# A change to a kernel

A Trainium2 kernel in Tile. Each change is traced through the code before it is run; then its result is given, and at the end why.

## The kernel

This version passes the check below.

~~~python
from contextlib import ExitStack
import concourse.bass as bass
import concourse.tile as tile
from concourse import mybir
from concourse.masks import make_identity
from concourse._compat import with_exitstack
F32 = mybir.dt.float32
F32R = mybir.dt.float32r
BF16 = mybir.dt.bfloat16
U16 = mybir.dt.uint16
I32 = mybir.dt.int32
AF = mybir.ActivationFunctionType
ALU = mybir.AluOpType
AX = mybir.AxisListType
P = 128
HALF = 512
EPS = 1e-5
@with_exitstack
def general_path(
    ctx: ExitStack,
    tc: tile.TileContext,
    x: bass.AP,
    adj: bass.AP,
    nodemask: bass.AP,
    g_weight: bass.AP,
    g_w_ih: bass.AP,
    g_w_hh: bass.AP,
    g_b_ih: bass.AP,
    g_b_hh: bass.AP,
    c_w: bass.AP,
    c_b: bass.AP,
    c_gamma: bass.AP,
    c_beta: bass.AP,
    out: bass.AP,
):
    nc = tc.nc
    B, N, C = x.shape
    L = g_weight.shape[0]
    NB = N // P
    NH = N // HALF
    BH = HALF // P
    assert C == P
    const = ctx.enter_context(tc.tile_pool(name="const", bufs=1))
    adjp = ctx.enter_context(tc.tile_pool(name="adjp", bufs=10))
    work = ctx.enter_context(tc.tile_pool(name="work", bufs=2))
    small = ctx.enter_context(tc.tile_pool(name="small", bufs=2))
    dram = ctx.enter_context(tc.tile_pool(name="dram", bufs=1, space=bass.MemoryType.DRAM))
    ps_m = ctx.enter_context(tc.tile_pool(name="ps_m", bufs=1, space=bass.MemoryType.PSUM))
    ps_t = ctx.enter_context(tc.tile_pool(name="ps_t", bufs=2, space=bass.MemoryType.PSUM))
    def acc(tag, name):
        return ps_m.tile([P, HALF], F32, tag=tag, name=name)
    def tmp(name):
        return ps_t.tile([P, HALF], F32, tag="tmp", name=name)
    adjT_d = [dram.tile([N, N], F32, tag=f"adjT{b}", name=f"adjT_d{b}") for b in range(B)]
    xmid_d = [dram.tile([N, C], F32, tag=f"xmid{b}", name=f"xmid_d{b}") for b in range(B)]
    def load_x(b):
        xt = work.tile([P, NB, C], F32, tag="x", name=f"x{b}")
        nc.sync.dma_start(xt, x[b].rearrange("(k p) c -> p k c", p=P))
        return xt
    def load_rows(src, name):
        ts = []
        for j in range(NB):
            t = adjp.tile([P, N], F32, tag="adj", name=f"{name}_{j}")
            nc.sync.dma_start(t, src[j * P : (j + 1) * P, :])
            ts.append(t)
        return ts
    ident = const.tile([P, P], F32, tag="ident", name="ident")
    make_identity(nc, ident)
    eps_t = const.tile([P, 1], F32, tag="eps", name="eps_t")
    nc.vector.memset(eps_t, EPS)
    x0 = load_x(0)
    w_g = const.tile([P, L, C], F32, tag="w_g", name="w_g")
    nc.sync.dma_start(w_g, g_weight.rearrange("l c d -> c l d"))
    w_c = const.tile([P, L, C], F32, tag="w_c", name="w_c")
    w_ihT = const.tile([P, L, 3 * C], F32, tag="w_ihT", name="w_ihT")
    w_hhT = const.tile([P, L, 3 * C], F32, tag="w_hhT", name="w_hhT")
    maskT = const.tile([P, B * NB], F32, tag="maskT", name="maskT")
    NV = 2 * 3 * L + 3 * L
    vecs = const.tile([P, NV], F32, tag="vecs", name="vecs")
    brz = const.tile([P, 3 * L], F32, tag="brz", name="brz")
    with tc.tile_pool(name="prep", bufs=2) as prep:
        for src, dst in ((g_w_hh, w_hhT), (g_w_ih, w_ihT)):
            for i in range(L):
                wn = prep.tile([P, 3, C], F32, tag="wn", name="wn")
                nc.scalar.dma_start(wn, src[i].rearrange("(g p) c -> p g c", p=P))
                pt = tmp("pt_w")
                for g in range(3):
                    nc.tensor.transpose(pt[:, g * P : (g + 1) * P], wn[:, g, :], ident)
                nc.vector.tensor_copy(dst[:, i, :], pt[:, : 3 * P])
        vn = prep.tile([NV, C], F32, tag="vn", name="vn")
        r0 = 0
        for src in (g_b_ih, g_b_hh):
            nc.scalar.dma_start(vn[r0 : r0 + 3 * L, :], src.rearrange("l (g c) -> (l g) c", c=C))
            r0 += 3 * L
        for src in (c_b, c_gamma, c_beta):
            nc.scalar.dma_start(vn[r0 : r0 + L, :], src)
            r0 += L
        pt = tmp("pt_v")
        nc.tensor.transpose(pt[:, :NV], vn, ident[:NV, :NV])
        nc.vector.tensor_copy(vecs, pt[:, :NV])
        nc.vector.tensor_add(brz, vecs[:, : 3 * L], vecs[:, 3 * L : 6 * L])
        mn = prep.tile([P, P], F32, tag="mn", name="mn")
        nc.scalar.dma_start(mn, nodemask.rearrange("b (k p) -> (b k) p", p=P))
        pt = tmp("pt_m")
        nc.tensor.transpose(pt[:, :P], mn, ident)
        nc.vector.tensor_copy(maskT, pt[:, : B * NB])
    nc.scalar.dma_start(w_c, c_w.rearrange("l c d -> c l d"))
    def b_in(i):
        return vecs[:, 3 * i + 2 : 3 * i + 3]
    def b_hn(i):
        return vecs[:, 3 * L + 3 * i + 2 : 3 * L + 3 * i + 3]
    def cvec(kind, i):
        o = 6 * L + kind * L + i
        return vecs[:, o : o + 1]
    feat_pool = ctx.enter_context(tc.tile_pool(name="feat", bufs=1))
    feat = [feat_pool.tile([P, N], F32, tag=f"f{b}", name=f"feat{b}") for b in range(B)]
    def norm_transposed(xt, name):
        stats = small.tile([P, NB, 6], F32, tag="ln_st", name=f"st_{name}")
        mv = small.tile([P, NB, 2], F32, tag="ln_mv", name=f"mv_{name}")
        for k in range(NB):
            nc.vector.bn_stats(stats[:, k, :], xt[:, k, :])
            nc.vector.bn_aggr(mv[:, k, :], stats[:, k, :])
        rs = small.tile([P, NB], F32, tag="ln_rs", name=f"rs_{name}")
        nc.scalar.activation(rs, mv[:, :, 1], AF.Sqrt, bias=eps_t)
        nc.vector.reciprocal(rs, rs)
        y = work.tile([P, NB, C], F32, tag="y", name=f"y_{name}", bufs=1)
        hT = work.tile([P, N], F32, tag="h", name=f"h_{name}", bufs=4)
        for hf in range(NH):
            pt = tmp(f"pt_{name}_{hf}")
            for q in range(BH):
                k = hf * BH + q
                nc.vector.tensor_scalar(
                    y[:, k, :], xt[:, k, :], mv[:, k, 0:1], rs[:, k : k + 1], ALU.subtract, ALU.mult
                )
                nc.tensor.transpose(pt[:, q * P : (q + 1) * P], y[:, k, :], ident)
            nc.scalar.activation(hT[:, hf * HALF : (hf + 1) * HALF], pt, AF.Relu)
        return hT
    def features_times(w, hT, hw, g, name):
        pt = tmp(f"hw_{name}_{g}")
        for q in range(BH):
            j = g * BH + q
            nc.tensor.matmul(pt[:, q * P : (q + 1) * P], hT[:, j * P : (j + 1) * P], w, start=True, stop=True)
        nc.vector.tensor_copy(hw[:, g * HALF : (g + 1) * HALF], pt)
    def aggregate(pm, hw, rows, g):
        for q in range(BH):
            j = g * BH + q
            for hf in range(NH):
                nc.tensor.matmul(
                    pm[hf],
                    hw[:, j * P : (j + 1) * P],
                    rows[j][:, hf * HALF : (hf + 1) * HALF],
                    start=(j == 0),
                    stop=(j == NB - 1),
                )
    def transpose_rows(b, rows, m):
        t = work.tile([P, N], F32, tag="adjT", name=f"adjT{b}_{m}", bufs=NB)
        for hf in range(NH):
            pt = tmp(f"pt_adj{b}_{m}_{hf}")
            for q in range(BH):
                nc.tensor.transpose(
                    pt[:, q * P : (q + 1) * P], rows[hf * BH + q][:, m * P : (m + 1) * P], ident
                )
            nc.scalar.copy(t[:, hf * HALF : (hf + 1) * HALF], pt)
        nc.scalar.dma_start(adjT_d[b][m * P : (m + 1) * P, :], t)
        return t
    def gru_layer(b, i, hT, rows, rowsT):
        nm = f"{b}_{i}"
        hw = work.tile([P, N], F32, tag="hw", name=f"ghw{nm}")
        pm = [acc(f"m{hf}", f"pm{nm}_{hf}") for hf in range(NH)]
        for g in range(NH):
            features_times(w_g[:, i, :], hT, hw, g, f"g{nm}")
            if i > 0:
                upto = -(-NB * ((i - 1) * NH + g + 1) // ((L - 1) * NH))
                while len(rowsT) < upto:
                    rowsT.append(transpose_rows(b, rows, len(rowsT)))
            aggregate(pm, hw, rows, g)
        new = work.tile([P, N], F32, tag="h", name=f"h{nm}", bufs=4)
        for hf in range(NH):
            cols = slice(hf * HALF, (hf + 1) * HALF)
            hin = hT[:, cols]
            m = work.tile([P, HALF], F32, tag="m", name=f"m{nm}_{hf}")
            nc.scalar.copy(m, pm[hf])
            pr, pz, phn, pxn = (acc(t, f"{t}{nm}_{hf}") for t in ("g_r", "g_z", "g_hn", "g_xn"))
            def part(po, wT, g, rhs, start, stop):
                nc.tensor.matmul(po, wT[:, i, g * C : (g + 1) * C], rhs, start=start, stop=stop)
            part(pr, w_hhT, 0, hin, True, False)
            part(pz, w_hhT, 1, hin, True, False)
            part(phn, w_hhT, 2, hin, True, True)
            part(pr, w_ihT, 0, m, False, True)
            part(pxn, w_ihT, 2, m, True, True)
            part(pz, w_ihT, 1, m, False, True)
            r = work.tile([P, HALF], F32, tag="r", name=f"r{nm}_{hf}")
            z = work.tile([P, HALF], F32, tag="z", name=f"z{nm}_{hf}")
            nc.scalar.activation(r, pr, AF.Sigmoid, bias=brz[:, 3 * i : 3 * i + 1])
            nc.vector.scalar_tensor_tensor(r, phn, b_hn(i), r, ALU.add, ALU.mult)
            nc.vector.tensor_add(r, pxn, r)
            nc.scalar.activation(z, pz, AF.Sigmoid, bias=brz[:, 3 * i + 1 : 3 * i + 2])
            nc.scalar.activation(r, r, AF.Tanh, bias=b_in(i))
            ho = new[:, cols]
            nc.vector.tensor_sub(ho, hin, r)
            nc.vector.tensor_mul(ho, ho, z)
            nc.vector.tensor_add(ho, ho, r)
        return new
    def conv_layer(b, i, hT, rows, stats, tags):
        hw = work.tile([P, N], F32, tag="hw", name=f"chw{b}_{i}")
        pm = [acc(t, f"pc{b}_{i}_{t}") for t in tags]
        for g in range(NH):
            features_times(w_c[:, i, :], hT, hw, g, f"c{b}_{i}")
        for g in range(NH):
            aggregate(pm, hw, rows, g)
        for hf in range(NH):
            dst = feat[b][:, hf * HALF : (hf + 1) * HALF]
            nc.scalar.activation(dst, pm[hf], AF.Relu, bias=cvec(0, i))
            nc.vector.bn_stats(stats[:, b * NH + hf, :], dst)
    def tail_norm(b, xt, hT):
        for hf in range(NH):
            pt = tmp(f"pt_x{b}_{hf}")
            for q in range(BH):
                k = hf * BH + q
                nc.tensor.transpose(pt[:, q * P : (q + 1) * P], hT[:, k * P : (k + 1) * P], ident)
            for q in range(BH):
                k = hf * BH + q
                nc.vector.scalar_tensor_tensor(
                    xt[:, k, :],
                    pt[:, q * P : (q + 1) * P],
                    maskT[:, b * NB + k : b * NB + k + 1],
                    xt[:, k, :],
                    ALU.mult,
                    ALU.add,
                )
        nc.gpsimd.dma_start(xmid_d[b].rearrange("(k p) c -> p k c", p=P), xt)
        return norm_transposed(xt, f"mid{b}")
    stats = small.tile([P, B * NH, 6], F32, tag="bn_st", name="stats0")
    xt = x0
    hT = norm_transposed(xt, "in0")
    behind = None
    for b in range(B):
        rows = load_rows(adj[b], f"adj{b}")
        rowsT = []
        hT = gru_layer(b, 0, hT, rows, rowsT)
        if behind is not None:
            conv_layer(b - 1, 0, *behind, stats, ("m0", "m1"))
        hT = gru_layer(b, 1, hT, rows, rowsT)
        if b + 1 < B:
            xt_next = load_x(b + 1)
            hT_next = norm_transposed(xt_next, f"in{b + 1}")
        for i in range(2, L):
            hT = gru_layer(b, i, hT, rows, rowsT)
        cT = tail_norm(b, xt, hT)
        behind = (cT, rowsT)
        if b + 1 < B:
            xt, hT = xt_next, hT_next
    conv_layer(B - 1, 0, *behind, stats, ("m0", "m1"))
    def affine(i, stats):
        mv = small.tile([P, 2], F32, tag="bn_mv", name=f"bn_mv{i}")
        nc.vector.bn_aggr(mv, stats.rearrange("p k s -> p (k s)"))
        sc = small.tile([P, 1], F32, tag="bn_sc", name=f"bn_sc{i}")
        sh = small.tile([P, 1], F32, tag="bn_sh", name=f"bn_sh{i}")
        nc.scalar.activation(sc, mv[:, 1:2], AF.Sqrt, bias=eps_t)
        nc.vector.reciprocal(sc, sc)
        nc.vector.tensor_mul(sc, sc, cvec(1, i))
        nc.vector.tensor_mul(sh, mv[:, 0:1], sc)
        nc.vector.tensor_sub(sh, cvec(2, i), sh)
        return sc, sh
    def normalized(b, i, sc, sh):
        hT = work.tile([P, N], F32, tag="h", name=f"bn{b}_{i}", bufs=4)
        nc.scalar.activation(hT, feat[b], AF.Identity, bias=sh, scale=sc)
        return hT
    sc, sh = affine(0, stats)
    for i in range(1, L):
        stats = small.tile([P, B * NH, 6], F32, tag="bn_st", name=f"stats{i}")
        for b in range(B):
            rows = load_rows(adjT_d[b], f"adjTl{b}_{i}")
            hT = normalized(b, i, sc, sh)
            conv_layer(b, i, hT, rows, stats, ("m0", "m1") if b % 2 == 0 else ("g_r", "g_z"))
        sc, sh = affine(i, stats)
    for b in range(B):
        xt = work.tile([P, NB, C], F32, tag="x", name=f"xo{b}")
        nc.sync.dma_start(xt, xmid_d[b].rearrange("(k p) c -> p k c", p=P))
        hT = normalized(b, L, sc, sh)
        for hf in range(NH):
            pt = tmp(f"pt_o{b}_{hf}")
            for q in range(BH):
                k = hf * BH + q
                nc.tensor.transpose(pt[:, q * P : (q + 1) * P], hT[:, k * P : (k + 1) * P], ident)
            xh = xt[:, hf * BH : (hf + 1) * BH, :].rearrange("p k c -> p (k c)")
            nc.vector.tensor_add(xh, pt, xh)
        nc.gpsimd.dma_start(out[b].rearrange("(k p) c -> p k c", p=P), xt)
@with_exitstack
def exact_path(
    ctx: ExitStack,
    tc: tile.TileContext,
    flag_i,
    x: bass.AP,
    adj: bass.AP,
    nodemask: bass.AP,
    g_weight: bass.AP,
    g_w_ih: bass.AP,
    g_w_hh: bass.AP,
    g_b_ih: bass.AP,
    g_b_hh: bass.AP,
    c_w: bass.AP,
    c_b: bass.AP,
    c_gamma: bass.AP,
    c_beta: bass.AP,
    out: bass.AP,
):
    nc = tc.nc
    B, N, C = x.shape
    L = g_weight.shape[0]
    NB = N // P
    NH = N // HALF
    BH = HALF // P
    assert C == P
    const = ctx.enter_context(tc.tile_pool(name="const", bufs=1))
    small = ctx.enter_context(tc.tile_pool(name="small", bufs=2))
    dram = ctx.enter_context(tc.tile_pool(name="dram", bufs=1, space=bass.MemoryType.DRAM))
    ps_m = ctx.enter_context(tc.tile_pool(name="ps_m", bufs=1, space=bass.MemoryType.PSUM))
    ps_t = ctx.enter_context(tc.tile_pool(name="ps_t", bufs=2, space=bass.MemoryType.PSUM))
    def acc(tag, name):
        return ps_m.tile([P, HALF], F32, tag=tag, name=name)
    def tmp(name):
        return ps_t.tile([P, HALF], F32, tag="tmp", name=name)
    adjT_d = [dram.tile([P, NB, N], BF16, tag=f"adjT{b}", name=f"adjT_d{b}") for b in range(B)]
    xmid_d = [dram.tile([N, C], F32, tag=f"xmid{b}", name=f"xmid_d{b}") for b in range(B)]
    hmid_d = [dram.tile([P, N], F32, tag=f"hmid{b}", name=f"hmid_d{b}") for b in range(B)]
    ident = const.tile([P, P], F32, tag="ident", name="ident")
    make_identity(nc, ident)
    eps_t = const.tile([P, 1], F32, tag="eps", name="eps_t")
    nc.vector.memset(eps_t, EPS)
    ones = const.tile([P, 1], F32, tag="ones", name="ones")
    nc.vector.memset(ones, 1.0)
    low = const.tile([P, B * NB], F32, tag="low", name="low")
    w_c = const.tile([P, L, C], F32, tag="w_c", name="w_c")
    w_mT = const.tile([P, L, 3 * C], F32, tag="w_mT", name="w_mT")
    w_hhT = const.tile([P, L, 3 * C], F32, tag="w_hhT", name="w_hhT")
    maskT = const.tile([P, B * NB], F32, tag="maskT", name="maskT")
    NV = 2 * 3 * L + 3 * L
    vecs = const.tile([P, NV], F32, tag="vecs", name="vecs")
    brz = const.tile([P, 3 * L], F32, tag="brz", name="brz")
    def b_in(i):
        return vecs[:, 3 * i + 2 : 3 * i + 3]
    def b_hn(i):
        return vecs[:, 3 * L + 3 * i + 2 : 3 * L + 3 * i + 3]
    def cvec(kind, i):
        o = 6 * L + kind * L + i
        return vecs[:, o : o + 1]
    def load_weights(prep):
        w_g = prep.tile([P, L, C], F32, tag="w_g", name="w_g", bufs=1)
        nc.sync.dma_start(w_g, g_weight.rearrange("l c d -> c l d"))
        for src in (g_w_hh, g_w_ih):
            for i in range(L):
                wn = prep.tile([P, 3, C], F32, tag="wn", name="wn")
                nc.scalar.dma_start(wn, src[i].rearrange("(g p) c -> p g c", p=P))
                pt = tmp("pt_w")
                for g in range(3):
                    nc.tensor.transpose(pt[:, g * P : (g + 1) * P], wn[:, g, :], ident)
                if src is g_w_hh:
                    nc.vector.tensor_copy(w_hhT[:, i, :], pt[:, : 3 * P])
                    continue
                w_ihT = prep.tile([P, 3 * C], F32, tag="w_ihT", name="w_ihT", bufs=1)
                nc.vector.tensor_copy(w_ihT, pt[:, : 3 * P])
                pg = tmp("pt_g")
                nc.tensor.transpose(pg[:, :P], w_g[:, i, :], ident)
                w_gT = prep.tile([P, P], F32, tag="w_gT", name="w_gT", bufs=1)
                nc.vector.tensor_copy(w_gT, pg[:, :P])
                pw = tmp("pt_wm")
                nc.tensor.matmul(pw[:, : 3 * P], w_gT, w_ihT, start=True, stop=True)
                nc.vector.tensor_copy(w_mT[:, i, :], pw[:, : 3 * P])
        vn = prep.tile([NV, C], F32, tag="vn", name="vn", bufs=1)
        r0 = 0
        for src in (g_b_ih, g_b_hh):
            nc.scalar.dma_start(vn[r0 : r0 + 3 * L, :], src.rearrange("l (g c) -> (l g) c", c=C))
            r0 += 3 * L
        for src in (c_b, c_gamma, c_beta):
            nc.scalar.dma_start(vn[r0 : r0 + L, :], src)
            r0 += L
        pt = tmp("pt_v")
        nc.tensor.transpose(pt[:, :NV], vn, ident[:NV, :NV])
        nc.vector.tensor_copy(vecs, pt[:, :NV])
        nc.vector.tensor_add(brz, vecs[:, : 3 * L], vecs[:, 3 * L : 6 * L])
        mn = prep.tile([P, P], F32, tag="mn", name="mn", bufs=1)
        nc.scalar.dma_start(mn, nodemask.rearrange("b (k p) -> (b k) p", p=P))
        pt = tmp("pt_m")
        nc.tensor.transpose(pt[:, :P], mn, ident)
        nc.vector.tensor_copy(maskT, pt[:, : B * NB])
        nc.scalar.dma_start(w_c, c_w.rearrange("l c d -> c l d"))
    def features_times(work, w, hT, hw, g, name):
        pt = tmp(f"hw_{name}_{g}")
        for q in range(BH):
            j = g * BH + q
            src = hT[:, j * P : (j + 1) * P]
            if w is None:
                nc.tensor.transpose(pt[:, q * P : (q + 1) * P], src, ident)
            else:
                nc.tensor.matmul(pt[:, q * P : (q + 1) * P], src, w, start=True, stop=True)
        cols = slice(g * HALF, (g + 1) * HALF)
        nc.scalar.copy(hw[0][:, cols], pt)
        nc.vector.tensor_sub(hw[1][:, cols], pt, hw[0][:, cols].bitcast(F32))
    def aggregate(pm, hw, rows, g):
        for q in range(BH):
            j = g * BH + q
            for s in range(2):
                for hf in range(NH):
                    nc.tensor.matmul(
                        pm[hf],
                        hw[s][:, j * P : (j + 1) * P],
                        rows[j][:, hf * HALF : (hf + 1) * HALF],
                        start=(j == 0 and s == 0),
                        stop=(j == NB - 1 and s == 1),
                    )
    with ExitStack() as st:
        rowp = st.enter_context(tc.tile_pool(name="rowp", bufs=18))
        work = st.enter_context(tc.tile_pool(name="work", bufs=2))
        rawd = st.enter_context(tc.tile_pool(name="rawd", bufs=2, space=bass.MemoryType.DRAM))
        def load_x(b):
            xt = work.tile([P, NB, C], F32, tag="x", name=f"x{b}", bufs=4)
            nc.scalar.dma_start(xt, x[b].rearrange("(k p) c -> p k c", p=P))
            return xt
        cast, raws = {}, {}
        def load_rows_first(b):
            ts = []
            for j in range(NB):
                f = work.tile([P, N], F32, tag="h", name=f"first{b}_{j}", bufs=7)
                nc.sync.dma_start(f, adj[b][j * P : (j + 1) * P, :])
                t = rowp.tile([P, N], F32R, tag="row", name=f"row{b}_{j}")
                if j % 2 == 0:
                    nc.scalar.copy(t, f)
                else:
                    nc.gpsimd.tensor_copy(t, f)
                look(b, f, j)
                ts.append(t)
            transpose_rows(b, ts)
            return ts
        def copy_rows(b):
            raws[b] = rawd.tile([N, N], F32, tag="raw", name=f"raw{b}")
            with tc.issue_after(cast[b - 2].ins):
                for j in range(NB):
                    nc.gpsimd.dma_start(raws[b][j * P : (j + 1) * P, :], adj[b][j * P : (j + 1) * P, :])
        def load_rows(b):
            ts = []
            for j in range(NB):
                t = rowp.tile([P, N], F32R, tag="row", name=f"row{b}_{j}")
                nc.sync.dma_start(t.bitcast(F32), raws[b][j * P : (j + 1) * P, :])
                ts.append(t)
            transpose_rows(b, ts)
            return ts
        def look(b, row, j):
            lows = row.bitcast(U16).rearrange("p (n t) -> p n t", t=2)[:, :, 0]
            k = b * NB + j
            nc.vector.tensor_reduce(low[:, k : k + 1], lows, axis=AX.X, op=ALU.max)
        def transpose_rows(b, rows):
            adjT = work.tile([P, NB, N], BF16, tag="adjT", name=f"adjT{b}", bufs=1)
            for j in range(NB):
                t = work.tile([P, N], BF16, tag="half", name=f"half{b}_{j}", bufs=4)
                cast[b] = nc.gpsimd.tensor_copy(t, rows[j].bitcast(F32))
                nc.sync.dma_start_transpose(adjT[:, :, j * P : (j + 1) * P], t)
            nc.gpsimd.dma_start(adjT_d[b], adjT)
        def norm(xt, y, name):
            stats = small.tile([P, NB, 6], F32, tag="ln_st", name=f"st_{name}")
            mv = small.tile([P, NB, 2], F32, tag="ln_mv", name=f"mv_{name}")
            for k in range(NB):
                nc.vector.bn_stats(stats[:, k, :], xt[:, k, :])
                nc.vector.bn_aggr(mv[:, k, :], stats[:, k, :])
            rs = small.tile([P, NB], F32, tag="ln_rs", name=f"rs_{name}")
            nc.scalar.activation(rs, mv[:, :, 1], AF.Sqrt, bias=eps_t)
            nc.vector.reciprocal(rs, rs)
            ms = small.tile([P, NB], F32, tag="ln_ms", name=f"ms_{name}")
            nc.vector.scalar_tensor_tensor(ms, mv[:, :, 0], -1.0, rs, ALU.mult, ALU.mult)
            for k in range(NB):
                nc.scalar.activation(
                    y[:, k * P : (k + 1) * P], xt[:, k, :], AF.Relu, bias=ms[:, k : k + 1], scale=rs[:, k : k + 1]
                )
        def turn(y, name):
            hT = work.tile([P, N], F32, tag="h", name=f"h_{name}", bufs=7)
            for hf in range(NH):
                pt = tmp(f"pt_{name}_{hf}")
                for q in range(BH):
                    k = hf * BH + q
                    nc.tensor.transpose(pt[:, q * P : (q + 1) * P], y[:, k * P : (k + 1) * P], ident)
                nc.scalar.copy(hT[:, hf * HALF : (hf + 1) * HALF], pt)
            return hT
        def tail_norm(b, xt, hT):
            for hf in range(NH):
                pt = tmp(f"pt_x{b}_{hf}")
                for q in range(BH):
                    k = hf * BH + q
                    nc.tensor.transpose(pt[:, q * P : (q + 1) * P], hT[:, k * P : (k + 1) * P], ident)
                for q in range(BH):
                    k = hf * BH + q
                    nc.vector.scalar_tensor_tensor(
                        xt[:, k, :],
                        pt[:, q * P : (q + 1) * P],
                        maskT[:, b * NB + k : b * NB + k + 1],
                        xt[:, k, :],
                        ALU.mult,
                        ALU.add,
                    )
            y = work.tile([P, N], F32, tag="h", name=f"y_mid{b}", bufs=7)
            norm(xt, y, f"mid{b}")
            nc.scalar.dma_start(xmid_d[b].rearrange("(k p) c -> p k c", p=P), xt)
            return b, y
        def tail_turn(b, y):
            nc.scalar.dma_start(hmid_d[b], turn(y, f"mid{b}"))
        class Stream:
            def __init__(self, first):
                self.b, self.i, self.tag = first, 0, "AB"[first % 2]
                self.done = None
                self.prepare(first, first_x[first])
                self.prepare_turn()
                self.take(load_rows_first)
                self.looks = NB
            def prepare(self, b, xt):
                y = work.tile([P, N], F32, tag=f"y{self.tag}", name=f"y_in{b}", bufs=1)
                norm(xt, y, f"in{b}")
                self.ready = b, xt, y
            def prepare_turn(self):
                b, xt, y = self.ready
                self.ready = xt, y, turn(y, f"in{b}")
            def take(self, load=load_rows):
                self.xt, self.y, self.hT = self.ready
                self.rows = load(self.b)
                self.looks = 0
                if self.b + 2 < B:
                    copy_rows(self.b + 2)
            def split_step(self):
                nm = f"{self.b}_{self.i}"
                self.hw = [
                    work.tile([P, N], F32R, tag=f"hw{self.tag}{s}", name=f"ghw{s}_{nm}", bufs=1) for s in range(2)
                ]
                for g in range(NH):
                    if self.i > 0:
                        features_times(work, None, self.hT, self.hw, g, f"g{nm}")
                        continue
                    hi, lo, y = (t[:, g * HALF : (g + 1) * HALF] for t in (*self.hw, self.y))
                    nc.scalar.copy(hi, y)
                    nc.vector.tensor_sub(lo, y, hi.bitcast(F32))
            def agg_step(self, g):
                if g == 0:
                    self.pm = [acc(f"m{hf}", f"pm{self.b}_{self.i}_{hf}") for hf in range(NH)]
                aggregate(self.pm, self.hw, self.rows, g)
                if g == NH - 1:
                    self.m = []
                    for hf in range(NH):
                        m = work.tile([P, HALF], F32, tag="m", name=f"m{self.b}_{self.i}_{hf}", bufs=4)
                        nc.scalar.copy(m, self.pm[hf])
                        self.m.append(m)
            def gate_step(self, hf):
                i, nm = self.i, f"{self.b}_{self.i}_{hf}"
                if hf == 0:
                    self.new = work.tile([P, N], F32, tag="h", name=f"h{nm}", bufs=7)
                cols = slice(hf * HALF, (hf + 1) * HALF)
                hin, m = self.hT[:, cols], self.m[hf]
                pr, pz, phn, pxn = (acc(t, f"{t}{nm}") for t in ("g_r", "g_z", "g_hn", "g_xn"))
                def part(po, wT, g, rhs, start, stop):
                    nc.tensor.matmul(po, wT[:, i, g * C : (g + 1) * C], rhs, start=start, stop=stop)
                part(pr, w_hhT, 0, hin, True, False)
                part(pr, w_mT, 0, m, False, True)
                part(phn, w_hhT, 2, hin, True, True)
                part(pxn, w_mT, 2, m, True, True)
                part(pz, w_hhT, 1, hin, True, False)
                part(pz, w_mT, 1, m, False, True)
                r = work.tile([P, HALF], F32, tag="r", name=f"r{nm}")
                z = work.tile([P, HALF], F32, tag="z", name=f"z{nm}")
                nc.scalar.activation(r, pr, AF.Sigmoid, bias=brz[:, 3 * i : 3 * i + 1])
                nc.vector.scalar_tensor_tensor(r, phn, b_hn(i), r, ALU.add, ALU.mult)
                nc.vector.tensor_add(r, pxn, r)
                nc.scalar.activation(r, r, AF.Tanh, bias=b_in(i))
                nc.scalar.activation(z, pz, AF.Sigmoid, bias=brz[:, 3 * i + 1 : 3 * i + 2])
                ho = self.new[:, cols]
                nc.vector.tensor_sub(ho, hin, r)
                nc.vector.tensor_mul(ho, ho, z)
                last = nc.vector.tensor_add(ho, ho, r)
                if i == 0:
                    self.seen = last
                if hf == NH - 1:
                    self.hT = self.new
                    self.i += 1
            def behind(self):
                if self.done:
                    tail_turn(*self.done)
                    self.done = None
            def ahead(self):
                if self.b + 2 >= B:
                    return
                if self.i == 1:
                    self.next_x = load_x(self.b + 2)
                if self.i == 2:
                    self.prepare(self.b + 2, self.next_x)
                if self.i == 3:
                    self.prepare_turn()
            def finish(self):
                if self.i == L:
                    self.done = tail_norm(self.b, self.xt, self.hT)
                    self.b, self.i = self.b + 2, 0
                    if self.b < B:
                        self.take()
            def look_on(self):
                if self.i == 0 or self.looks == NB:
                    return
                with tc.issue_after(self.seen.ins):
                    for _ in range(3):
                        if self.looks < NB:
                            look(self.b, self.rows[self.looks], self.looks)
                            self.looks += 1
        first_x = [load_x(b) for b in range(2)]
        with tc.tile_pool(name="prep", bufs=3) as prep:
            load_weights(prep)
        sa, sb = Stream(0), Stream(1)
        def half_step(one, two, first=False):
            if one.i > 0:
                one.split_step()
            if not first:
                two.gate_step(0)
                two.gate_step(1)
            if one.i == 0:
                one.split_step()
            one.agg_step(0)
            one.behind()
            if not first:
                two.ahead()
            one.look_on()
            one.agg_step(1)
            if not first:
                two.finish()
        for s in range(B // 2 * L):
            half_step(sa, sb, s == 0)
            half_step(sb, sa)
        sb.gate_step(0)
        sa.behind()
        sb.gate_step(1)
        sb.finish()
        sb.behind()
    worst = small.tile([P, 1], F32, tag="worst", name="worst")
    nc.vector.tensor_reduce(worst, low, axis=AX.X, op=ALU.max)
    pt = tmp("pt_flag")
    nc.tensor.matmul(pt[:1, :1], worst, ones, start=True, stop=True)
    nc.vector.tensor_copy(flag_i, pt[:1, :1])
    feat_pool = ctx.enter_context(tc.tile_pool(name="feat", bufs=1))
    adjp = ctx.enter_context(tc.tile_pool(name="adjp", bufs=12))
    work = ctx.enter_context(tc.tile_pool(name="work2", bufs=2))
    feat = [feat_pool.tile([P, N], F32, tag=f"f{b}", name=f"feat{b}") for b in range(B)]
    def load_adjT(b, i):
        ts = []
        for j in range(NB):
            t = adjp.tile([P, N], BF16, tag="packed", name=f"packed{b}_{i}_{j}")
            nc.sync.dma_start(t, adjT_d[b][:, j, :])
            r = adjp.tile([P, N], F32R, tag="wide", name=f"wide{b}_{i}_{j}")
            if j % 3 == 1:
                nc.scalar.copy(r, t)
            else:
                nc.vector.tensor_copy(r, t)
            ts.append(r)
        return ts
    def affine(i, stats):
        mv = small.tile([P, 2], F32, tag="bn_mv", name=f"bn_mv{i}")
        nc.vector.bn_aggr(mv, stats.rearrange("p k s -> p (k s)"))
        sc = small.tile([P, 1], F32, tag="bn_sc", name=f"bn_sc{i}")
        sh = small.tile([P, 1], F32, tag="bn_sh", name=f"bn_sh{i}")
        nc.scalar.activation(sc, mv[:, 1:2], AF.Sqrt, bias=eps_t)
        nc.vector.reciprocal(sc, sc)
        nc.vector.tensor_mul(sc, sc, cvec(1, i))
        nc.vector.tensor_mul(sh, mv[:, 0:1], sc)
        nc.vector.tensor_sub(sh, cvec(2, i), sh)
        return sc, sh
    def conv_input(b, i, aff):
        hT = work.tile([P, N], F32, tag="h", name=f"bn{b}_{i}")
        if i == 0:
            nc.sync.dma_start(hT, hmid_d[b])
        else:
            nc.scalar.activation(hT, feat[b], AF.Identity, bias=aff[1], scale=aff[0])
        return hT
    def conv_hw(b, i, hT):
        hw = [work.tile([P, N], F32R, tag=f"hw{s}", name=f"chw{s}_{b}_{i}") for s in range(2)]
        for g in range(NH):
            features_times(work, w_c[:, i, :], hT, hw, g, f"c{b}_{i}")
        return hw
    def conv_out(b, i, hw, rows, stats):
        pm = [acc(t, f"pc{b}_{i}_{t}") for t in (("m0", "m1") if b % 2 == 0 else ("g_r", "g_z"))]
        for g in range(NH):
            aggregate(pm, hw, rows, g)
        for hf in range(NH):
            dst = feat[b][:, hf * HALF : (hf + 1) * HALF]
            nc.scalar.activation(dst, pm[hf], AF.Relu, bias=cvec(0, i))
            nc.vector.bn_stats(stats[:, b * NH + hf, :], dst)
    aff = None
    for i in range(L):
        stats = small.tile([P, B * NH, 6], F32, tag="bn_st", name=f"stats{i}")
        hw = conv_hw(0, i, conv_input(0, i, aff))
        for b in range(B):
            rows = load_adjT(b, i)
            hw_next = conv_hw(b + 1, i, conv_input(b + 1, i, aff)) if b + 1 < B else None
            conv_out(b, i, hw, rows, stats)
            hw = hw_next
        aff = affine(i, stats)
    for b in range(B):
        xt = work.tile([P, NB, C], F32, tag="x", name=f"xo{b}", bufs=4)
        nc.sync.dma_start(xt, xmid_d[b].rearrange("(k p) c -> p k c", p=P))
        hT = conv_input(b, L, aff)
        for hf in range(NH):
            pt = tmp(f"pt_o{b}_{hf}")
            for q in range(BH):
                k = hf * BH + q
                nc.tensor.transpose(pt[:, q * P : (q + 1) * P], hT[:, k * P : (k + 1) * P], ident)
            xh = xt[:, hf * BH : (hf + 1) * BH, :].rearrange("p k c -> p (k c)")
            nc.vector.tensor_add(xh, pt, xh)
        nc.gpsimd.dma_start(out[b].rearrange("(k p) c -> p k c", p=P), xt)
@with_exitstack
def kernel_body(ctx: ExitStack, tc: tile.TileContext, *args):
    nc = tc.nc
    flagp = ctx.enter_context(tc.tile_pool(name="flagp", bufs=1))
    flag_i = flagp.tile([1, 1], I32, tag="flag", name="flag_i")
    exact_path(tc, flag_i, *args)
    inexact = nc.values_load(flag_i, min_val=0, max_val=1 << 24)
    with tc.If(inexact > 0):
        general_path(tc, *args)
_INS = [
    "x",
    "adj",
    "nodemask",
    "L0_gnn_weight",
    "L0_gnn_w_ih",
    "L0_gnn_w_hh",
    "L0_gnn_b_ih",
    "L0_gnn_b_hh",
    "L1_gnn_W",
    "L1_gnn_b",
    "L1_gnn_gamma",
    "L1_gnn_beta",
]
_OUTS = [((16, 1024, 128), "float32")]
def kernel(**inputs):
    import numpy as _np
    import concourse.bacc as _bacc
    import concourse.tile as _tile
    from concourse import mybir as _mybir
    from concourse.bass_utils import run_bass_kernel_spmd as _run
    nc = _bacc.Bacc("TRN2", target_bir_lowering=False, num_devices=1)
    arrays, args = {}, []
    for name in _INS:
        a = _np.ascontiguousarray(inputs[name])
        arrays[f"in_{name}_dram"] = a
        args.append(nc.dram_tensor(f"in_{name}_dram", a.shape, _mybir.dt.from_np(a.dtype), kind="ExternalInput").ap())
    for i, (shape, dtype) in enumerate(_OUTS):
        dt = _mybir.dt.from_np(_np.dtype(dtype))
        args.append(nc.dram_tensor(f"out_{i}_dram", shape, dt, kind="ExternalOutput").ap())
    with _tile.TileContext(nc) as tc:
        kernel_body(tc, *args)
    r = _run(nc, [arrays], core_ids=[0])
    got = tuple(r.results[0][f"out_{i}_dram"] for i in range(len(_OUTS)))
    return got[0]
~~~

## The check

Each version is built for the chip and then run in the instruction-level simulator with its race detector on. The run must end, and the outputs must be finite and agree with the reference within bounds. A version can fail by a data race, a semaphore race, a deadlock, NaN or inf, wrong values, a read of memory that it has not written, or a refusal by the build. The simulator fills memory that was never written with NaN and refuses most reads of bytes that still belong to an earlier tile. Tile gives a tile its slot at its first write; tiles of one tag take their slots in the order in which the code first writes them, while other ready work may be reordered; a deadlock over slots is found when the kernel is built.

## Change 1, to the kernel above

~~~diff
--- before.py
+++ after.py
@@ -413,11 +413,11 @@
         rowp = st.enter_context(tc.tile_pool(name="rowp", bufs=18))
         work = st.enter_context(tc.tile_pool(name="work", bufs=2))
         rawd = st.enter_context(tc.tile_pool(name="rawd", bufs=2, space=bass.MemoryType.DRAM))
-        def load_x(b):
+        def load_x(b, eng):
             xt = work.tile([P, NB, C], F32, tag="x", name=f"x{b}", bufs=4)
-            nc.scalar.dma_start(xt, x[b].rearrange("(k p) c -> p k c", p=P))
+            eng.dma_start(xt, x[b].rearrange("(k p) c -> p k c", p=P))
             return xt
-        cast, raws = {}, {}
+        raws = {}
         def load_rows_first(b):
             ts = []
             for j in range(NB):
@@ -430,32 +430,26 @@
                     nc.gpsimd.tensor_copy(t, f)
                 look(b, f, j)
                 ts.append(t)
-            transpose_rows(b, ts)
             return ts
         def copy_rows(b):
             raws[b] = rawd.tile([N, N], F32, tag="raw", name=f"raw{b}")
-            with tc.issue_after(cast[b - 2].ins):
-                for j in range(NB):
-                    nc.gpsimd.dma_start(raws[b][j * P : (j + 1) * P, :], adj[b][j * P : (j + 1) * P, :])
+            for j in range(NB):
+                nc.gpsimd.dma_start(raws[b][j * P : (j + 1) * P, :], adj[b][j * P : (j + 1) * P, :])
         def load_rows(b):
             ts = []
             for j in range(NB):
                 t = rowp.tile([P, N], F32R, tag="row", name=f"row{b}_{j}")
                 nc.sync.dma_start(t.bitcast(F32), raws[b][j * P : (j + 1) * P, :])
                 ts.append(t)
-            transpose_rows(b, ts)
             return ts
         def look(b, row, j):
             lows = row.bitcast(U16).rearrange("p (n t) -> p n t", t=2)[:, :, 0]
             k = b * NB + j
             nc.vector.tensor_reduce(low[:, k : k + 1], lows, axis=AX.X, op=ALU.max)
-        def transpose_rows(b, rows):
-            adjT = work.tile([P, NB, N], BF16, tag="adjT", name=f"adjT{b}", bufs=1)
-            for j in range(NB):
-                t = work.tile([P, N], BF16, tag="half", name=f"half{b}_{j}", bufs=4)
-                cast[b] = nc.gpsimd.tensor_copy(t, rows[j].bitcast(F32))
-                nc.sync.dma_start_transpose(adjT[:, :, j * P : (j + 1) * P], t)
-            nc.gpsimd.dma_start(adjT_d[b], adjT)
+        def transpose_rows(b, row, j, adjT):
+            t = work.tile([P, N], BF16, tag="half", name=f"half{b}_{j}", bufs=4)
+            nc.gpsimd.tensor_copy(t, row.bitcast(F32))
+            nc.sync.dma_start_transpose(adjT[:, :, j * P : (j + 1) * P], t)
         def norm(xt, y, name):
             stats = small.tile([P, NB, 6], F32, tag="ln_st", name=f"st_{name}")
             mv = small.tile([P, NB, 2], F32, tag="ln_mv", name=f"mv_{name}")
@@ -498,10 +492,10 @@
                     )
             y = work.tile([P, N], F32, tag="h", name=f"y_mid{b}", bufs=7)
             norm(xt, y, f"mid{b}")
-            nc.scalar.dma_start(xmid_d[b].rearrange("(k p) c -> p k c", p=P), xt)
+            nc.gpsimd.dma_start(xmid_d[b].rearrange("(k p) c -> p k c", p=P), xt)
             return b, y
         def tail_turn(b, y):
-            nc.scalar.dma_start(hmid_d[b], turn(y, f"mid{b}"))
+            nc.gpsimd.dma_start(hmid_d[b], turn(y, f"mid{b}"))
         class Stream:
             def __init__(self, first):
                 self.b, self.i, self.tag = first, 0, "AB"[first % 2]
@@ -509,7 +503,7 @@
                 self.prepare(first, first_x[first])
                 self.prepare_turn()
                 self.take(load_rows_first)
-                self.looks = NB
+                self.looked = True
             def prepare(self, b, xt):
                 y = work.tile([P, N], F32, tag=f"y{self.tag}", name=f"y_in{b}", bufs=1)
                 norm(xt, y, f"in{b}")
@@ -520,9 +514,7 @@
             def take(self, load=load_rows):
                 self.xt, self.y, self.hT = self.ready
                 self.rows = load(self.b)
-                self.looks = 0
-                if self.b + 2 < B:
-                    copy_rows(self.b + 2)
+                self.turned, self.looked = 0, False
             def split_step(self):
                 nm = f"{self.b}_{self.i}"
                 self.hw = [
@@ -584,7 +576,7 @@
                 if self.b + 2 >= B:
                     return
                 if self.i == 1:
-                    self.next_x = load_x(self.b + 2)
+                    self.next_x = load_x(self.b + 2, nc.gpsimd)
                 if self.i == 2:
                     self.prepare(self.b + 2, self.next_x)
                 if self.i == 3:
@@ -596,14 +588,23 @@
                     if self.b < B:
                         self.take()
             def look_on(self):
-                if self.i == 0 or self.looks == NB:
+                if self.i == 0:
                     return
-                with tc.issue_after(self.seen.ins):
-                    for _ in range(3):
-                        if self.looks < NB:
-                            look(self.b, self.rows[self.looks], self.looks)
-                            self.looks += 1
-        first_x = [load_x(b) for b in range(2)]
+                if self.turned == 0:
+                    self.adjT = work.tile([P, NB, N], BF16, tag="adjT", name=f"adjT{self.b}", bufs=1)
+                    if self.b + 2 < B:
+                        copy_rows(self.b + 2)
+                if self.turned == NB:
+                    return
+                for j in range(self.turned, min(self.turned + 3, NB)):
+                    if not self.looked:
+                        with tc.issue_after(self.seen.ins):
+                            look(self.b, self.rows[j], j)
+                    transpose_rows(self.b, self.rows[j], j, self.adjT)
+                self.turned = min(self.turned + 3, NB)
+                if self.turned == NB:
+                    nc.gpsimd.dma_start(adjT_d[self.b], self.adjT)
+        first_x = [load_x(b, nc.sync) for b in range(2)]
         with tc.tile_pool(name="prep", bufs=3) as prep:
             load_weights(prep)
         sa, sb = Stream(0), Stream(1)
@@ -623,14 +624,15 @@
             one.agg_step(1)
             if not first:
                 two.finish()
-        for s in range(B // 2 * L):
-            half_step(sa, sb, s == 0)
-            half_step(sb, sa)
-        sb.gate_step(0)
-        sa.behind()
-        sb.gate_step(1)
-        sb.finish()
-        sb.behind()
+        with tc.manual_schedule(engines={mybir.EngineType.Pool, mybir.EngineType.SP}):
+            for s in range(B // 2 * L):
+                half_step(sa, sb, s == 0)
+                half_step(sb, sa)
+            sb.gate_step(0)
+            sa.behind()
+            sb.gate_step(1)
+            sb.finish()
+            sb.behind()
     worst = small.tile([P, 1], F32, tag="worst", name="worst")
     nc.vector.tensor_reduce(worst, low, axis=AX.X, op=ALU.max)
     pt = tmp("pt_flag")
~~~

### Trace

1. Hunks in order.
- `load_x(b, eng)`: takes an engine; tag "x", 4 slots, unchanged.
- `cast` is gone, and `load_rows_first` and `load_rows` no longer call `transpose_rows`. Tags "row" (18 slots) and "h" (7) are involved.
- `copy_rows`: the `issue_after` on the cast is dropped; DRAM tag "raw", `bufs=2`.
- `transpose_rows(b, row, j, adjT)`: now one row per call; tag "half", 4 slots, and a caller's adjT.
- `tail_norm` and `tail_turn`: stores of xmid and hmid move from the scalar queue to the gpsimd queue.
- `Stream.__init__` and `take`: `looks` is replaced by `turned` and `looked`; `copy_rows` leaves `take`.
- `ahead`: loads x on gpsimd.
- `look_on`: now creates the "adjT" tile (1 slot), calls `copy_rows`, does three looks and three transposes a call, and stores adjT after the last.
- `first_x` loads on sync.
- The main loop and its tail are wrapped in `tc.manual_schedule` for Pool and SP.

2. Sizes. x is (16, 1024, 128), so B = 16, N = 1024, NB = 8, NH = 2. L is not printed. In the passing code a batch from 2 on is looked at three rows a call, and only at i >= 1. All eight of a batch's columns of `low` are needed by the later `tensor_reduce(worst, low, ...)`, so at least three such calls occur and L >= 4. With three calls, the new `turned` goes 0, 3, 6, 8, so the adjT store is reached at i = 3.

3. Names. Does every `load_x` caller pass an engine? `load_x(b, nc.sync)` and `load_x(self.b + 2, nc.gpsimd)` both do. `cast` has no remaining reader, and neither does `looks`. `self.seen` is set in `gate_step` at i == 0, before any look at i >= 1. For the first two batches `self.looked = True` is set after `take`, so their rows are not looked at twice; `load_rows_first` did that. Names resolve.

4. Raw copies. Does `copy_rows(b + 2)` precede the read in `load_rows(b + 2)`? The copy is traced at i = 1 in `look_on`, and the read is in `take`, called from `finish` when i == L. The write comes first, and Tile tracks the dependence through the "raw" tile. `raws[4]` is written once batch 2 is under way, after the loads of `raws[2]` were traced. That is consistent even with Pool in code order.

5. First trips of the loop, tracking i.
- s = 0, `half_step(sa, sb, True)`: sa.i = 0, and `look_on` returns.
- s = 0, `half_step(sb, sa)`: sa's gates bring sa.i to 1; sb.i = 0, and sb's `look_on` returns.
- s = 1, `half_step(sa, sb)`: sb's gates bring sb.i to 1. sa.look_on runs with i = 1 and turned = 0: it makes adjT0, issues `copy_rows(2)`, then transposes j = 0, 1, 2. turned becomes 3, with no store.
- s = 1, `half_step(sb, sa)`: sa.i becomes 2. sb.look_on runs with i = 1 and turned = 0: it makes adjT1, issues `copy_rows(3)`, then transposes j = 0, 1, 2 of batch 1.
- s = 2, sa: i = 2, transposes j = 3, 4, 5 into adjT0.
- s = 2, sb: the same rows into adjT1.
- s = 3, sa: j = 6, 7, then `nc.gpsimd.dma_start(adjT_d[self.b], self.adjT)`.

6. Do adjT0 and adjT1 have separate slots? The line is `work.tile([P, NB, N], BF16, tag="adjT", name=f"adjT{self.b}", bufs=1)`. The tag is the plain string "adjT" and does not contain `self.tag`, unlike "y" and "hw", which carry the stream letter. Only the name carries the batch. So both streams share one slot.

7. Who takes the slot, and who frees it? adjT0's first write is `dma_start_transpose` for j = 0 at s = 1. Its release depends on every accessor, among them the transposes j = 3 to 7 at s = 2 and s = 3, and the store at s = 3. adjT1's first write is the transpose for j = 0 of batch 1, at s = 1 in the second half step. It needs the slot that adjT0 still holds.

8. Could the remaining adjT0 writes run ahead of adjT1's first write? Both are `nc.sync.dma_start_transpose`, on SP. SP is listed in `tc.manual_schedule(engines={Pool, SP})`; by its name and argument, this keeps the written order on those two engines. Its implementation is not printed. In that order SP reads: adjT0 j = 0..2, adjT1 j = 0..2, adjT0 j = 3..5, and so on. The fourth waits for the slot; the slot waits for the seventh to eleventh and for the Pool store; those stand behind the fourth. That is a closed cycle, on the first trips, whatever the data.

9. If SP were free to reorder, would the cycle open? The "half" tiles are first written in code order: half0_0..2, half1_0..2, half0_3... Batch 1's three would hold three of the four slots, and half0_3 could use the last one, so adjT0 might finish. The cycle therefore rests on the kept order, which the wrapped block asks for. In the passing code `transpose_rows` wrote all eight rows and stored adjT before another batch's adjT was traced, so one slot sufficed there.

10. Remaining places, briefly. The moved stores and loads on gpsimd are plain DMAs with no cast, legal on that queue. Do the spread-out transposes form two transposing streams, which the Trainium skill's DMA page warns corrupt each other? All are issued from SP, so there is one stream. The "row" tiles are transposed later, until j = 7 at i = 3, but aggregation at the last i reads those rows anyway, so slot pressure on 18 hardly changes. Tile sizes and tags are unchanged, so no space question arises.

11. Weighing. The single certain fault is the shared one-slot "adjT" tag with two interleaved lifetimes, on an engine held to code order. No memory is overwritten, because the slot is not granted while adjT0 has accessors left. Nothing computes wrongly first, since the scheduler cannot place adjT1's first transpose. The forecast is a slot deadlock, found when the kernel is built.

Verdict before the run: it deadlocks (chance of passing: 4 in 100).

### Result

The version deadlocked.

~~~text
DeadlockException: Deadlock detected!
Tile adjT1_785 (needed by I-797, InstDmaTransposeAnt from kernel.py::452) is waiting for a slot of tag 'adjT' of pool 'work' (bufs=1); all of that tag's slots are held by adjT0_639.
Tile half0_4_934 (needed by I-935, InstTensorCopy from kernel.py::451) is waiting for a slot of tag 'half' of pool 'work' (bufs=4); all of that tag's slots are held by half0_3_931, half1_0_795, half1_1_798, half1_2_801.
Tile g_r2_0_1_1548 (needed by I-1552, InstMatmult from kernel.py::548) is waiting for a slot of tag 'g_r' of pool 'ps_m' (bufs=1); all of that tag's slots are held by g_r2_0_0_1528.
Tile g_hn2_0_1_1550 (needed by I-1554, InstMatmult from kernel.py::548) is waiting for a slot of tag 'g_hn' of pool 'ps_m' (bufs=1); all of that tag's slots are held by g_hn2_0_0_1530.
Tile g_z2_0_1_1549 (needed by I-1556, InstMatmult from kernel.py::548) is waiting for a slot of tag 'g_z' of pool 'ps_m' (bufs=1); all of that tag's slots are held by g_z2_0_0_1529.
If the tiles on a line above must be live at the same time, raise bufs= for their tag or give some of them another tag.
  line 749, in kernel: with _tile.TileContext(nc) as tc:
~~~

## Trying a fix

Steps 6 to 8 found it: adjT1_785, at transpose I-797, waits for the one "adjT" slot, held by adjT0_639. The "half" line follows: half0_4_934 waits behind half0_3_931 and three half1 tiles. A repair must end each adjT lifetime within one `look_on` call.

~~~diff
--- before.py
+++ after.py
@@ -450,5 +450,5 @@
             t = work.tile([P, N], BF16, tag="half", name=f"half{b}_{j}", bufs=4)
             nc.gpsimd.tensor_copy(t, row.bitcast(F32))
-            nc.sync.dma_start_transpose(adjT[:, :, j * P : (j + 1) * P], t)
+            nc.sync.dma_start_transpose(adjT[:, :, j % 3 * P : (j % 3 + 1) * P], t)
         def norm(xt, y, name):
             stats = small.tile([P, NB, 6], F32, tag="ln_st", name=f"st_{name}")
@@ -592,17 +592,17 @@
                     return
                 if self.turned == 0:
-                    self.adjT = work.tile([P, NB, N], BF16, tag="adjT", name=f"adjT{self.b}", bufs=1)
                     if self.b + 2 < B:
                         copy_rows(self.b + 2)
                 if self.turned == NB:
                     return
-                for j in range(self.turned, min(self.turned + 3, NB)):
+                first, end = self.turned, min(self.turned + 3, NB)
+                adjT = work.tile([P, NB, 3 * P], BF16, tag="adjT", name=f"adjT{self.b}_{first}", bufs=2)
+                for j in range(first, end):
                     if not self.looked:
                         with tc.issue_after(self.seen.ins):
                             look(self.b, self.rows[j], j)
-                    transpose_rows(self.b, self.rows[j], j, self.adjT)
-                self.turned = min(self.turned + 3, NB)
-                if self.turned == NB:
-                    nc.gpsimd.dma_start(adjT_d[self.b], self.adjT)
+                    transpose_rows(self.b, self.rows[j], j, adjT)
+                self.turned = end
+                nc.gpsimd.dma_start(adjT_d[self.b][:, :, first * P : end * P], adjT[:, :, : (end - first) * P])
         first_x = [load_x(b, nc.sync) for b in range(2)]
         with tc.tile_pool(name="prep", bufs=3) as prep:
~~~

Each group is transposed and stored before the other stream's group begins in written order, so no kept order closes a cycle. Two tiles of 6 KiB per partition replace one of 16 KiB, whereas a second full tile might not fit. The last group stores only its two written blocks. The remaining risk is a second fault under the kept Pool and SP order, such as a semaphore race, which the deadlock hid. Chance of passing: 77 in 100.

The patched version passed the check.

The pass confirms that the slot cycle is gone; a chip run was not made. The patch cures the fault, keeping the written order and the three-row spread, and gives up the single store of a whole batch for three partial stores. Of the cause, "must end each adjT lifetime within one `look_on` call" is too strong: a tag per stream, carrying `self.tag`, would also give each stream's tile its own slot, provided that a second full tile fits, and is untested here.

## Why change 1 failed

The rule, from the code and the message: on an engine kept in written order, one slot cannot serve two tiles when the second tile's first write is written, on that engine, before an access of the first tile. The original kernel was protected because its `transpose_rows` wrote all eight rows and the store of one batch before any row of another.

On a chip. The build stops while the instructions are being ordered, so no program exists and nothing reaches a chip.

The trace in hindsight. The forecast of a deadlock was right, for the right cause, which steps 6 to 8 decided. Step 8 read the order from the name `manual_schedule`, whose implementation is not printed; the message supports that reading, since half0_3 still holds its slot, as it would behind the blocked transposes.

Step 9 is false in "The cycle therefore rests on the kept order". In the written order of tag "half", half1_3 comes after half0_5 and before half0_6. With SP free, half1_0 to half1_3 would hold all four slots while adjT1 waits, half0_6 would get none, and adjT0 still could not finish. A build without the kept order was not run.

Step 8 is false in "the slot waits for the seventh to eleventh": with SP order 0..2, 0..2, 3..5, 3..5, 6..7, adjT0's remaining transposes are the seventh to ninth, thirteenth and fourteenth. The cycle stands.

The patch both shortens the lifetimes and gives the tag two slots, so its pass does not show which of the two was needed; by the written order, either one parts adjT0 from adjT1.

To carry over. When a change spreads the writes of a one-slot tile over several calls, and two streams alternate those calls, check that no access of the first tile has to wait behind the second tile's first write, through the kept order of an engine or through the slots of another tag; otherwise give each stream's tile a slot of its own.
